# A change to a kernel

A Trainium2 kernel in Tile. Each change is traced through the code before it is run; then its result is given, and at the end why.

## The inputs

From the reference program:

~~~python
kernel_name = 'mk_adaln_d2_jaxref_r8_fb59f9'
~~~

The reference program's inputs, by name, type and shape:

~~~text
L0_attn_x: float32 [32, 256, 128]
L0_attn_w_dk: float32 [128, 128]
L0_attn_b_dk: float32 [128]
L0_attn_w_dv: float32 [128, 128]
L0_attn_b_dv: float32 [128]
L0_attn_w_uk: float32 [128, 128]
L0_attn_b_uk: float32 [128]
L0_attn_w_uv: float32 [128, 128]
L0_attn_b_uv: float32 [128]
L0_attn_w_o: float32 [128, 128]
L0_attn_b_o: float32 [128]
L0_ffn_gate_w: float32 [128, 8]
L0_ffn_w1: float32 [8, 128, 512]
L0_ffn_w2: float32 [8, 512, 128]
L0_ffn_w3: float32 [8, 128, 512]
L0_c: float32 [32, 128]
L0_wmod: float32 [128, 768]
L1_attn_in_proj_w: float32 [512, 128]
L1_attn_out_proj_w: float32 [128, 256]
L1_attn_conv_w_f: float32 [256, 4]
L1_attn_conv_b_f: float32 [256]
L1_attn_x_proj_w_f: float32 [40, 256]
L1_attn_dt_w_f: float32 [256, 8]
L1_attn_dt_b_f: float32 [256]
L1_attn_A_log_f: float32 [256, 16]
L1_attn_D_f: float32 [256]
L1_attn_conv_w_b: float32 [256, 4]
L1_attn_conv_b_b: float32 [256]
L1_attn_x_proj_w_b: float32 [40, 256]
L1_attn_dt_w_b: float32 [256, 8]
L1_attn_dt_b_b: float32 [256]
L1_attn_A_log_b: float32 [256, 16]
L1_attn_D_b: float32 [256]
L1_attn_ln1_g: float32 [128]
L1_attn_ln1_b: float32 [128]
L1_attn_ln_g: float32 [128]
L1_attn_ln_b: float32 [128]
L1_attn_kan_coef: float32 [2, 128, 128, 8]
L1_ffn_gate_w: float32 [128, 8]
L1_ffn_gate_b: float32 [8]
L1_ffn_w1: float32 [8, 128, 512]
L1_ffn_b1: float32 [8, 512]
L1_ffn_w2: float32 [8, 512, 128]
L1_ffn_b2: float32 [8, 128]
L1_c: float32 [32, 128]
L1_wmod: float32 [128, 768]
~~~

## The kernel

This version passes the check below. Parts that the changes do not touch are left out, as marked.

~~~python
import itertools
import math
from contextlib import ExitStack
import numpy as np
import concourse.bacc as bacc
import concourse.bass as bass
import concourse.tile as tile
from concourse import mybir
from concourse.bass_utils import run_bass_kernel_spmd
from concourse.masks import make_identity, make_upper_triangular
F32 = mybir.dt.float32
U32 = mybir.dt.uint32
I32 = mybir.dt.int32
AF = mybir.ActivationFunctionType
ALU = mybir.AluOpType
AX = mybir.AxisListType
PSUM = bass.MemoryType.PSUM
DRAM = bass.MemoryType.DRAM
P = 128
D = 128
T = 256
H = 16
DH = 8
HP = 32
E = 8
FF = 512
NF = FF // P
CAP = 80
LAST = 16
FIRST = 16
FIN_X, FIN_G, FIN_S = D, 2 * D, 3 * D
FIN = 3 * D + 1
CHUNKS = 6 * (4,) + 4 * (2,)
BR = 2 * P
WID = D + 2
WBUF = 3
ROW = 2 * FF + NF * D
DI = 256
NB = DI // P
DS = 16
DTR = 8
DC = 4
CG = P // DS
RG = 32
NQ = RG // CG
GRID = 8
MOD = 6 * D
SA, CA, GA, SB, CB, GB = range(6)
ROUND = 12582912.0
BIG = 1.0e30
MANUAL = {mybir.EngineType.PE, mybir.EngineType.Activation, mybir.EngineType.DVE, mybir.EngineType.Pool}
TURN = 6.283185
COLS = {}
# ... lines 54 to 60 left out
NCOLS = sum(n for _, n in COLS.values())
def body(ctx: ExitStack, tc: tile.TileContext, a: dict, out: bass.AP):
# ... lines 63 to 66 left out
    def pool(stack, name, bufs=1, space=None):
        return stack.enter_context(tc.tile_pool(name=name, bufs=bufs, **({"space": space} if space else {})))
# ... lines 69 to 71 left out
    ident = const.tile([P, P], F32, tag="ident", name="ident")
    make_identity(nc, ident)
    mhalf = const.tile([P, 4], F32, tag="mhalf", name="mhalf")
    nc.gpsimd.memset(mhalf[:], -0.5)
    halfpi = const.tile([P, 1], F32, tag="halfpi", name="halfpi")
    nc.gpsimd.memset(halfpi[:], math.pi / 2)
    cols = const.tile([P, NCOLS], F32, tag="cols", name="cols")
    nc.sync.dma_start(cols[:], a["cols"])
    def col(name, i=0, n=1):
        at = COLS[name][0] + i
        return cols[:, at : at + n]
    iota_e = const.tile([P, E], F32, tag="iota_e", name="iota_e")
# ... lines 84 to 86 left out
    def load_x(ps):
        for p in ps:
            xt = res.tile([P, 4, D], F32, tag=f"x{p}", name=f"x{p}")
            nc.sync.dma_start(xt[:], x_in[:, 4 * p : 4 * p + 4, :])
            xs.append(xt)
    mods = []
    with ExitStack() as st:
        mp = pool(st, "modp", 2)
        mps = pool(st, "modps", 2, PSUM)
        for layer in range(2):
            cT = mp.tile([P, n_b], F32, tag="cT", name="cT")
            nc.sync.dma_start(cT[:], a[f"cT{layer}"])
            wmod = mp.tile([P, MOD], F32, tag="wmod", name="wmod")
            nc.sync.dma_start(wmod[:], a[f"wmod{layer}"])
            load_x(range(1) if layer == 0 else range(1, n_p))
            sc = mp.tile([P, n_b], F32, tag="sc", name="sc")
            nc.scalar.activation(sc[:], cT[:], AF.Silu)
            mod = mp.tile([n_b, MOD], F32, tag="mod", name="mod")
            for half in range(2):
                ps = mps.tile([n_b, MOD // 2], F32, tag="ps", name="ps")
# ... lines 107 to 112 left out
            for which in (GA, GB):
                cut = mod[:, which * D : (which + 1) * D]
                sign = mp.tile([n_b, D], F32, tag="sign", name="sign")
                nc.vector.tensor_scalar(sign[:], cut, 0.0, 2.0, ALU.is_ge, ALU.mult)
                nc.vector.tensor_scalar(sign[:], sign[:], -1.0, None, ALU.add)
                size = mp.tile([n_b, D], F32, tag="size", name="size")
# ... lines 119 to 121 left out
            mod_d = scratch.tile([n_b, MOD], F32, tag=f"mod{layer}", name=f"mod{layer}")
            nc.sync.dma_start(mod_d[:], mod[:])
            mods.append(mod_d)
    def per_row(mod, which, n):
        v = mod[:, :, which * D : (which + 1) * D]
        return v.unsqueeze(2).to_broadcast([P, n, 2, D])
    def tiles(t, n):
        return t.rearrange("p (b t) d -> p b t d", b=n)
    def transposed(ps, src, n):
        for t in range(n):
            nc.tensor.transpose(ps[:, t * P : (t + 1) * P], src[:, t, :], ident[:])
    names, named = itertools.count(), ""
    def over_e(v, n):
        return v.unsqueeze(2).to_broadcast([P, n, E])
    def restart(prefix):
        nonlocal names, named
        names, named = itertools.count(), prefix
    def wide(pl, n=n_t):
        k = f"{named}w{next(names)}"
        return pl.tile([P, n, E], F32, tag=k, name=k)
    def thin(pl, n=n_t):
        k = f"{named}t{next(names)}"
        return pl.tile([P, n], F32, tag=k, name=k)
    def first_max(pl, v, n=n_t):
        m = thin(pl, n)
        nc.vector.tensor_reduce(m[:], v[:], AX.X, ALU.max)
        eq = wide(pl, n)
        nc.vector.tensor_tensor(eq[:], v[:], over_e(m[:], n), ALU.is_equal)
        at = wide(pl, n)
        nc.vector.tensor_scalar(at[:], eq[:], -float(E), float(E), ALU.mult, ALU.add)
        nc.vector.tensor_tensor(at[:], at[:], iota_e[:].unsqueeze(1).to_broadcast([P, n, E]), ALU.add)
        first = thin(pl, n)
        nc.vector.tensor_reduce(first[:], at[:], AX.X, ALU.min)
        nc.vector.tensor_tensor(eq[:], at[:], over_e(first[:], n), ALU.is_equal)
        return m, eq
    upper = const.tile([P, P], F32, tag="upper", name="upper")
    make_upper_triangular(nc, upper[:])
    ones = const.tile([P, P], F32, tag="ones", name="ones")
    nc.gpsimd.memset(ones[:], 1.0)
    def running(pl, bank, hot, n):
        flat_hot = hot[:].rearrange("p t e -> p (t e)")
        ps = bank()[:, : n * E]
        nc.tensor.matmul(ps[:], ones[:], flat_hot, start=True, stop=True)
        k = f"{named}{next(names)}"
        tots = pl.tile([P, E, n], F32, tag=f"tots{k}", name=f"tots{k}")
        nc.vector.tensor_copy(tots[:], ps[:].rearrange("p (t e) -> p e t", e=E))
        cont = pl.tile([P, E, n], F32, tag=f"cont{k}", name=f"cont{k}")
        nc.gpsimd.memset(cont[:], 1.0)
        nc.gpsimd.memset(cont[:, :, 0:1], 0.0)
        so_far = pl.tile([P, E, n], F32, tag=f"sofar{k}", name=f"sofar{k}")
# ... lines 172 to 179 left out
        nc.vector.tensor_tensor(tots[:], so_far[:], tots[:], ALU.subtract)
        ps = bank()[:, : n * E]
        nc.tensor.matmul(ps[:], upper[:], flat_hot, start=True, stop=True)
        return tots, so_far, ps
# ... lines 184 to 186 left out
    rc = pool(layer0, "r_const")
    rh = pool(layer0, "r_h")
    rt = pool(layer0, "r_t")
    rs = pool(layer0, "r_s", 2)
    gate0 = rc.tile([P, E], F32, tag="gate0", name="gate0")
    nc.sync.dma_start(gate0[:], a["gate_w0"])
    room = E * n_tok
    rows_in = scratch.tile([room + BR, WID], F32, tag="rows_in", name="rows_in")
    rows_out = scratch.tile([2 * n_tok, D], F32, tag="rows_out", name="rows_out")
    FILL = 16
    blank = rc.tile([P, FILL, WID], F32, tag="blank", name="blank")
    def blanked(part, parts):
# ... lines 199 to 202 left out
        flat = rows_in[0:room, :].rearrange("(p a k) w -> p a (k w)", p=P, k=FILL)
        ins = nc.scalar.dma_start(
            flat[:, part * n : (part + 1) * n, :],
            blank[:].rearrange("p k w -> p (k w)").unsqueeze(1).to_broadcast([P, n, FILL * WID]),
        )
        blanks.append(ins.ins.name)
        if part == 0:
            nc.scalar.dma_start(rows_in[room:, :].rearrange("(p k) w -> p k w", k=2), blank[:, 0:2, :])
    ids = rc.tile([P, n_t], F32, tag="ids", name="ids")
    nc.gpsimd.iota(ids[:], pattern=[[P, n_t]], base=0, channel_multiplier=1, allow_small_or_imprecise_dtypes=True)
    ids2 = rc.tile([P, n_t], F32, tag="ids2", name="ids2")
    nc.gpsimd.tensor_scalar(ids2[:], ids[:], float(n_tok), None, ALU.add)
    filled = rc.tile([P, E], F32, tag="filled", name="filled")
    nc.gpsimd.iota(
        filled[:], pattern=[[n_tok, E]], base=-1, channel_multiplier=0, allow_small_or_imprecise_dtypes=True
    )
    groups = {"in": [], "out": []}
    sync = mybir.DependencyInfo(mybir.DependencyClass.Sync, mybir.DependencyReason.DATA)
    blanks = []
    spacer = rc.tile([P, 1], F32, tag="spacer", name="spacer")
    def scattered(group, apart=False, **args):
        if apart:
            nc.gpsimd.memset(spacer[:], 0.0)
        ins = nc.gpsimd.indirect_dma_start(in_offset=None, **args).ins
        tc.declare_no_dep(ins, group=group, reason="rows of their own")
        tc.add_to_no_dep_group(group, ins)
        for b in blanks if group == "in" else ():
            tc.add_manual_dep(ins, b, sync, reason="blank rows first")
        groups[group].append(ins.name)
    def reads(group, ins):
        for name in groups[group]:
            tc.add_manual_dep(ins.ins, name, sync, reason="scattered rows")
    def normed(sp, to, src, eps, n=2):
        st6 = sp.tile([P, n, 6], F32, tag=f"st6_{n}", name="st6", bufs=3)
        mv = sp.tile([P, n, 2], F32, tag=f"mv_{n}", name="mv", bufs=3)
# ... lines 238 to 242 left out
        rstd = sp.tile([P, n], F32, tag=f"rstd_{n}", name="rstd", bufs=3)
        off = sp.tile([P, n], F32, tag=f"off_{n}", name="off", bufs=3)
# ... lines 245 to 255 left out
    def routed(first, n_rows, bank, apart):
        n = 2 * n_rows
        k = f"{n}_"
        hs = [rh.tile([P, n, WID], F32, tag=f"h{i}_{n}", name=f"h{i}_{n}") for i in range(2)]
        lg = rt.tile([P, n, E], F32, tag=k + "lg", name="lg")
        for i in range(n // 4):
            p = first // 2 + i
            mod = rs.tile([P, 2, 2 * D], F32, tag="mod", name="mod")
            for j in range(2):
                nc.sync.dma_start(mod[:, j, :], mods[0][2 * p + j, SB * D : (CB + 1) * D].partition_broadcast(P))
            h = hs[0][:, 4 * i : 4 * i + 4, 0:D]
            yield from normed(rs, h, xs[p], 1e-5, 4)
            nc.gpsimd.tensor_tensor(tiles(h, 2), tiles(h, 2), per_row(mod, CB - SB, 2), ALU.mult)
            nc.gpsimd.tensor_tensor(tiles(h, 2), tiles(h, 2), per_row(mod, 0, 2), ALU.add)
            yield
            hT = rs.tile([P, 512], F32, tag="hT", name="hT")
            ps = bank()
            transposed(ps, h, 4)
            nc.scalar.copy(hT[:], ps[:])
            yield
            nc.scalar.copy(hs[1][:, 4 * i : 4 * i + 4, 0:D], h)
            ps = bank()
            for t in range(4):
                nc.tensor.matmul(
# ... lines 280 to 286 left out
        def multiplier(to, m, base):
# ... lines 288 to 294 left out
            nc.vector.tensor_tensor(ex[:], base[:], over_e(m[:], n), ALU.subtract)
            nc.scalar.activation(ex[:], ex[:], AF.Exp)
            nc.vector.tensor_tensor(ex[:], ex[:], far[:], ALU.mult)
            tot = thin(rt, n)
            nc.vector.tensor_reduce(tot[:], ex[:], AX.X, ALU.add)
            nc.vector.reciprocal(to, tot[:])
        of_t = slice(2 * first, 2 * first + n)
        for to, of in zip(hs, (ids, ids2)):
            nc.gpsimd.tensor_copy(to[:, :, D], of[:, of_t])
        m1, hot1 = first_max(rt, lg, n)
        yield
        multiplier(hs[0][:, :, D + 1], m1, lg)
        yield
        rest = wide(rt, n)
# ... lines 309 to 311 left out
        yield
        multiplier(hs[1][:, :, D + 1], m2, rest)
        yield
        hot = wide(rt, n)
        nc.vector.tensor_tensor(hot[:], hot1[:], hot2[:], ALU.add)
        before, so_far, within = running(rt, bank, hot, n)
        nc.vector.tensor_tensor(before[:], before[:], filled[:].unsqueeze(2).to_broadcast([P, E, n]), ALU.add)
        nc.vector.tensor_tensor(filled[:], filled[:], so_far[:, :, n - 1], ALU.add)
        at = wide(rt, n)
# ... lines 321 to 324 left out
        for i, hot_i in enumerate((hot1, hot2)):
# ... lines 326 to 328 left out
            row_u = rt.tile([P, n], U32, tag=f"{k}row{i}", name=f"{k}row{i}")
            nc.vector.tensor_copy(row_u[:], row[:])
            rows_at.append(row_u)
        yield
        for t in range(n):
            for row_u, h in zip(rows_at, hs):
                scattered(
                    "in",
                    apart,
                    out=rows_in[:],
                    out_offset=bass.IndirectOffsetOnAxis(ap=row_u[:, t : t + 1], axis=0),
                    in_=h[:, t, :],
                )
            yield
    behind, banks = [], []
    with ExitStack() as st:
        wa = pool(st, "wa")
# ... lines 346 to 351 left out
        def a_bank():
            return ps_m.tile([P, 512], F32, tag="m", name="m")
        wuk, wuv, wo = (wa.tile([P, D], F32, tag=n, name=n) for n in ("wuk", "wuv", "wo"))
        downs = [wa.tile([P, D], F32, tag=n, name=n) for n in ("wdk", "wdv")]
        for t, n in (*zip(downs, ("w_dk", "w_dv")), (wuk, "w_uk"), (wuv, "w_uv"), (wo, "w_o")):
            nc.sync.dma_start(t[:], a[n])
        rows = wa.tile([P, 3, D], F32, tag="rows", name="rows")
        nc.sync.dma_start(rows[:].rearrange("p a d -> p (a d)"), a["rows"].partition_broadcast(P))
        cosT = wa.tile([P, 2, DH], F32, tag="cosT", name="cosT")
        sinT = wa.tile([P, 2, DH], F32, tag="sinT", name="sinT")
        nc.sync.dma_start(cosT[:], a["cos"][:, 0:2])
        nc.sync.dma_start(sinT[:], a["sin"][:, 0:2])
        w_kv = wa.tile([P, 2, D], F32, tag="w_kv", name="w_kv")
        for i, (down, up, bias) in enumerate(((downs[0], wuk, "b_dk"), (downs[1], wuv, "b_dv"))):
            ps = a_bank()
            nc.tensor.transpose(ps[:, :P], down[:], ident[:])
            downT = wa.tile([P, P], F32, tag=f"downT{i}", name=f"downT{i}")
            nc.vector.tensor_copy(downT[:], ps[:, :P])
# ... lines 370 to 372 left out
            ps = a_bank()
            nc.tensor.matmul(ps[:, :D], col(bias).to_broadcast([P, P]), up[:], start=True, stop=True)
            nc.vector.tensor_tensor(rows[:, i, :], rows[:, i, :], ps[:, :D], ALU.add)
        padded = {}
        for n, bufs in (("q", 4), ("k", 2), ("v", 4)):
            padded[n] = [pads.tile([P, 2, H, HP], F32, tag=f"{n}{i}", name=f"{n}{i}") for i in range(bufs)]
# ... lines 379 to 382 left out
        def pad(n, b):
            return padded[n][b % len(padded[n])]
        cosB = cosT[:].unsqueeze(2).to_broadcast([P, 2, H, DH])
        half = DH // 2
        def rope(to, src):
            turned = sp.tile([P, 2, H, DH], F32, tag="turned", name="turned")
            nc.gpsimd.tensor_tensor(to[:, :, :, 0:DH], src, cosB, ALU.mult)
            for lo, of in ((0, half), (half, 0)):
                nc.gpsimd.tensor_tensor(
                    turned[:, :, :, lo : lo + half],
                    src[:, :, :, of : of + half],
                    sinT[:, :, lo : lo + half].unsqueeze(2).to_broadcast([P, 2, H, half]),
                    ALU.mult,
                )
            nc.gpsimd.tensor_tensor(to[:, :, :, 0:DH], to[:, :, :, 0:DH], turned[:], ALU.add)
        def row_of(b):
            return xs[b // 2][:, 2 * (b % 2) : 2 * (b % 2) + 2, :]
        mod_of, kTs, qTs, qmTs = {}, {}, {}, {}
        def prepared(b):
            q_pad, k_pad, v_pad = (pad(n, b) for n in "qkv")
            mod = mod_of[b] = sp.tile([P, 3 * D], F32, tag="mod", name="mod", bufs=5)
            nc.sync.dma_start(mod[:], mods[0][b, 0 : 3 * D].partition_broadcast(P))
            h = sp.tile([P, 2, D], F32, tag="h", name="h", bufs=3)
# ... lines 406 to 414 left out
            hT = sp.tile([P, T], F32, tag="hT", name="hT")
            nc.scalar.copy(hT[:], ps[:, :T])
            yield
            kk = sp.tile([P, 2, D], F32, tag="kk", name="kk")
# ... lines 419 to 440 left out
        PREPARED = 8
        def heads_transposed(to, *of, g):
            ps = a_bank()
            for i, src in enumerate(of):
                for t in range(2):
                    at = i * T + t * P
                    nc.tensor.transpose(
                        ps[:, at : at + P], src[:, t, 4 * g : 4 * g + 4, :].rearrange("p h d -> p (h d)"), ident[:]
                    )
            nc.scalar.copy(to, ps[:, : len(of) * T].rearrange("p (i t) -> p i t", t=T))
        def turned(b):
            kqT = sp.tile([P, 2, 4, T], F32, tag="kqT", name="kqT", bufs=3)
            kTs[b], qTs[b] = kqT[:, 0], kqT[:, 1]
            for g in range(4):
                heads_transposed(kqT[:, :, g, :], pad("k", b), pad("q", b), g=g)
                yield
                yield
        UNITS_A = 8
        n_s = n_b * UNITS_A
        exs = {}
        def unit(to, k, stationary, moving):
            g, jp = divmod(k % UNITS_A, 2)
            for t in range(2):
                for i in range(2):
                    r = slice(HP * (2 * jp + i), HP * (2 * jp + i + 1))
                    yield to[:, i, t, :], stationary[r, g, t * P : (t + 1) * P], moving[r, g, :]
        def scores(k_e, k_m):
            work = []
            if 0 <= k_e < n_s:
                b = k_e // UNITS_A
                e = exs[k_e] = ps_e.tile([P, 2, 2, T], F32, tag="e", name="e")
                work.append(unit(e, k_e, kTs[b], qmTs[b]))
            found = None
            if 0 <= k_m < n_s:
                b = k_m // UNITS_A
                found = ps_x.tile([P, 2, 2, T], F32, tag="x", name="x")
                work.append(unit(found, k_m, qTs[b], kTs[b]))
            for pair in zip(*work):
                for to, lhs, rhs in pair:
                    nc.tensor.matmul(to, lhs, rhs, start=True, stop=True)
            if 0 <= k_e < n_s:
                ex = sp.tile([P, 2, 2, T], F32, tag="ex", name="ex", bufs=4)
                nc.scalar.activation(ex[:], exs[k_e][:], AF.Exp, scale=1.0 / math.sqrt(DH))
                exs[k_e] = ex
            if found is not None:
                b, i = divmod(k_m, UNITS_A)
                nc.vector.tensor_reduce(
# ... lines 488 to 494 left out
        def weighted(k):
            b, i = divmod(k, UNITS_A)
            g = i // 2
            if g == 0:
                oTs[b] = sp.tile([P, 4, T], F32, tag="oT", name="oT")
            pair = exs.pop(k), exs.pop(k + 1)
            o = ps_y.tile([P, 512], F32, tag="o", name="o")[:, :T]
# ... lines 502 to 512 left out
        def finished(b):
            oT = oTs.pop(b)
            ao = sp.tile([P, 2, D], F32, tag="ao", name="ao")
            for t in range(2):
                ps = a_bank()
                for g in range(4):
                    nc.tensor.transpose(ps[:, g * P : (g + 1) * P], oT[:, g, t * P : (t + 1) * P], ident[:])
                by_head = ps[:].rearrange("p (h d) -> p h d", d=HP)
                inv = sp.tile([P, H], F32, tag="inv", name="inv")
# ... lines 522 to 532 left out
            aoT = sp.tile([P, T], F32, tag="aoT", name="aoT")
# ... lines 534 to 540 left out
            y = sp.tile([P, 2, D], F32, tag="y", name="y")
# ... lines 542 to 551 left out
            nc.gpsimd.tensor_tensor(x, x, y[:], ALU.add)
        starts = list(itertools.accumulate(CHUNKS, initial=0))
        streams = []
        banks.append(a_bank)
        with tc.manual_schedule(engines=MANUAL):
            for s in range(-2 * UNITS_A - PREPARED, n_s + 9 * UNITS_A):
# ... lines 558 to 562 left out
                if s % 2 == 0 and 0 <= m < n_s:
                    b_m, g = m // UNITS_A, m % UNITS_A // 2
                    if g == 0:
                        qmTs[b_m] = sp.tile([P, 4, T], F32, tag="qmT", name="qmT")
                    heads_transposed(qmTs[b_m][:, g : g + 1, :], pad("q", b_m), g=g)
                b_p, i_p = divmod(s + 2 * UNITS_A + PREPARED, UNITS_A)
                if i_p == 0 and b_p < n_b:
                    streams.append(prepared(b_p))
                if i == 0 and 0 <= b + 2 < n_b:
                    streams.append(turned(b + 2))
                if i == 1 and 0 <= b - 1 < n_b:
                    streams.append(finished(b - 1))
                if i == 2 and b - 2 in range(4):
                    blanked(b - 2, 4)
                last = b >= n_b - 1
                if i == (0 if last else 2) and b - 1 in starts[1:-1]:
                    c = starts.index(b - 1) - 1
                    behind.append(routed(starts[c], CHUNKS[c], lambda: banks[-1](), True))
                streams[:] = [w for w in streams if next(w, w) is not w]
                for _ in range(0 if s >= n_s else 2 if last or len(behind) > 1 else 1):
                    if behind and next(behind[0], behind) is behind:
                        behind.pop(0)
                if s > n_s + UNITS_A + 1 and not streams:
                    break
    state_space = ctx.enter_context(ExitStack())
    wc = state_space.enter_context(tc.tile_pool(name="wc", bufs=1, side="right"))
    kept = {}
    def weights_kept():
        out_w = wc.tile([P, NB, D], F32, tag="out_w", name="out_w")
        nc.sync.dma_start(out_w[:], a["out_wT"].rearrange("(n p) e -> p n e", p=P))
        in_w = wc.tile([P, 2 * DI], F32, tag="in_w", name="in_w")
        nc.sync.dma_start(in_w[:], a["in_wT"])
        taps = wc.tile([P, 2, NB, DC, P], F32, tag="taps", name="taps")
        nc.sync.dma_start(taps[:].rearrange("p d n c k -> p (d n c k)"), a["conv_rows"].partition_broadcast(P))
        for d in range(2):
            for n in range(NB):
                ins = nc.gpsimd.tensor_tensor(
                    taps[:, d, n],
                    taps[:, d, n],
                    in_w[:, n * P : (n + 1) * P].unsqueeze(1).to_broadcast([P, DC, P]),
                    ALU.mult,
                )
                tc.add_manual_dep(ins.ins, groups["out"][-1], sync, reason="not in front of the first blocks")
        xp = wc.tile([P, 2, NB, 4 * DS], F32, tag="xp", name="xp")
        dt_w = wc.tile([DTR + 1, 2, DI], F32, tag="dt_w", name="dt_w")
        for d in range(2):
            nc.sync.dma_start(xp[:, d], a["xpT"][d].rearrange("(n p) r -> p n r", p=P))
            nc.sync.dma_start(dt_w[:, d], a["dt_wT"][d])
        coef = wc.tile([P, 2, GRID, D], F32, tag="coef", name="coef")
        for i in range(2):
            nc.sync.dma_start(coef[:, i], a["coefT"][i].rearrange("k i j -> i k j"))
        gate1 = wc.tile([P, E], F32, tag="gate1", name="gate1")
        nc.sync.dma_start(gate1[:], a["gate_w1"])
        spread = wc.tile([P, NQ, CG, DS], F32, tag="spread", name="spread")
        nc.sync.dma_start(spread[:].rearrange("p q c s -> p (q c s)"), a["spread"])
        gather = wc.tile([P, NQ, RG], F32, tag="gather", name="gather")
        nc.sync.dma_start(gather[:].rearrange("p q c -> p (q c)"), a["gather"])
        a_neg = wc.tile([P, 2 * NB, DS], F32, tag="a_neg", name="a_neg")
        flat_a = a_neg[:].rearrange("p i s -> p (i s)")
        nc.scalar.activation(flat_a, col("A_log", 0, 2 * NB * DS), AF.Exp)
        nc.vector.tensor_scalar(flat_a, flat_a, -1.0, None, ALU.mult)
        spread_a = wc.tile([P, 2 * NB, NQ, CG, DS], F32, tag="spread_a", name="spread_a")
        skip = wc.tile([P, 2 * NB, P], F32, tag="skip", name="skip")
        for i in range(2 * NB):
            nc.vector.tensor_tensor(
                spread_a[:, i].rearrange("p q c s -> p (q c) s"),
                spread[:].rearrange("p q c s -> p (q c) s"),
                a_neg[:, i, :].unsqueeze(1).to_broadcast([P, NQ * CG, DS]),
                ALU.mult,
            )
            nc.vector.tensor_scalar(skip[:, i, :], ident[:], col("D", i), None, ALU.mult)
        das = [wc.tile([P, 4 * T + 1], F32, tag=f"da{i}", name=f"da{i}") for i in range(3)]
        for t in das:
            nc.gpsimd.memset(t[:, :: T], 0.0)
        behind = wc.tile([4 * DS, 1], F32, tag="behind", name="behind")
        nc.vector.tensor_copy(behind[:], ident[: 4 * DS, DTR : DTR + 1])
        bc_d = scratch.tile([n_b, 2, CG, DS, 2 * T], F32, tag="bc_d", name="bc_d")
        turn = wc.tile([P, 2], F32, tag="turn", name="turn")
        nc.vector.tensor_scalar(turn[:, 0:1], col("ln_g"), 1.0 / (2 * math.pi), None, ALU.mult)
        nc.vector.tensor_scalar(turn[:, 1:2], col("ln_b"), 1.0 / (2 * math.pi), None, ALU.mult)
        rounds = wc.tile([P, 2], F32, tag="rounds", name="rounds")
        nc.gpsimd.memset(rounds[:, 0:1], ROUND)
        nc.gpsimd.memset(rounds[:, 1:2], -ROUND)
        kept.update(locals())
    with ExitStack() as st:
# ... lines 648 to 653 left out
        iota_p = bc.tile([P, 1], F32, tag="iota_p", name="iota_p")
        nc.gpsimd.iota(iota_p[:], pattern=[[0, 1]], base=0, channel_multiplier=1, allow_small_or_imprecise_dtypes=True)
        iota_k = bc.tile([P, n_blocks], F32, tag="iota_k", name="iota_k")
# ... lines 657 to 659 left out
        empty = bc.tile([P, E], F32, tag="empty", name="empty")
# ... lines 661 to 663 left out
        banks.append(lambda: ps_m.tile([P, 512], F32, tag="m", name="m"))
        behind.append(routed(starts[-2], CHUNKS[-1], banks[-1], False))
        for _ in range(4):
            next(behind[-1])
        while behind:
            behind[:] = [w for w in behind if next(w, w) is not w]
        restart("k")
        blocks = thin(bc, E)
        nc.vector.tensor_tensor(blocks[:], filled[:], empty[:], ALU.subtract)
        nc.vector.tensor_scalar(blocks[:], blocks[:], 1.0 / BR, 0.5 - 0.5 / BR, ALU.mult, ALU.add)
        nc.vector.tensor_scalar(blocks[:], blocks[:], ROUND, None, ALU.add)
        nc.vector.tensor_scalar(blocks[:], blocks[:], -ROUND, None, ALU.add)
        upto = thin(bc, E)
        nc.vector.tensor_tensor_scan(upto[:], ones[:, :E], blocks[:], 0.0, ALU.mult, ALU.add)
        past = wide(bc, n_blocks)
        nc.vector.tensor_tensor(
# ... lines 680 to 684 left out
        of = thin(bc, n_blocks)
        nc.vector.tensor_reduce(of[:], past[:], AX.X, ALU.add)
        nc.vector.tensor_tensor(past[:], past[:], blocks[:].unsqueeze(1).to_broadcast([P, n_blocks, E]), ALU.mult)
        at = thin(bc, n_blocks)
        nc.vector.tensor_reduce(at[:], past[:], AX.X, ALU.add)
# ... lines 690 to 693 left out
        at_u = bc.tile([P, n_blocks], U32, tag="at_u", name="at_u")
# ... lines 695 to 698 left out
        same = thin(bc, n_blocks)
        nc.vector.tensor_tensor(same[:, WBUF:], of[:, WBUF:], of[:, : n_blocks - WBUF], ALU.is_equal)
        nc.vector.scalar_tensor_tensor(
            w_at[:, WBUF:], same[:, WBUF:], float(2 * E * P), w_at[:, WBUF:], ALU.mult, ALU.add
        )
        w_u = bc.tile([P, n_blocks], U32, tag="w_u", name="w_u")
        nc.vector.tensor_copy(w_u[:], w_at[:])
        ws = [bc.tile([P, ROW], F32, tag=f"w{i}", name=f"w{i}") for i in range(WBUF)]
        two_rows = rows_in[:].rearrange("(r k) w -> r (k w)", k=2)
        def block(j, sure):
            w = ws[j % WBUF]
            nc.gpsimd.indirect_dma_start(
                out=w[:],
# ... lines 712 to 714 left out
                bounds_check=E * P - 1,
                oob_is_err=False,
            )
            h = bp.tile([P, 2, WID], F32, tag="h", name="h", bufs=5)
# ... lines 719 to 725 left out
            to_u = bp.tile([P, 2], U32, tag="to_u", name="to_u", bufs=5)
            nc.vector.tensor_copy(to_u[:], h[:, :, D])
            ps = ps_m.tile([P, 512], F32, tag="m", name="m")
            for t in range(2):
                nc.tensor.transpose(ps[:, t * P : (t + 1) * P], h[:, t, 0:D], ident[:])
            hT = bp.tile([P, BR], F32, tag="hT", name="hT")
            nc.vector.tensor_copy(hT[:], ps[:, :BR])
            g = bp.tile([P, NF, BR], F32, tag="g", name="g")
            for half in range(2):
                cut = slice(half * NF // 2, (half + 1) * NF // 2)
                pa = ps_h.tile([P, NF // 2, BR], F32, tag="pa", name="pa")
                pb = ps_h.tile([P, NF // 2, BR], F32, tag="pb", name="pb")
# ... lines 738 to 743 left out
            po = ps_o.tile([P, 512], F32, tag="po", name="po")
            o = op.tile([P, 2, D], F32, tag="o", name="o")
            for t in range(2):
# ... lines 747 to 757 left out
                args = dict(
# ... lines 759 to 761 left out
                    bounds_check=2 * n_tok - 1,
                    oob_is_err=False,
                )
                if sure:
                    scattered("out", **args)
                else:
                    nc.gpsimd.indirect_dma_start(in_offset=None, **args)
        n_sure = 2 * n_tok // BR + E // 2
        more_f = bc.tile([1, 1], F32, tag="more_f", name="more_f")
        nc.vector.tensor_scalar(more_f[:], upto[0:1, E - 1 : E], float(n_sure), None, ALU.is_gt)
        more = bc.tile([1, 1], I32, tag="more", name="more")
        nc.vector.tensor_copy(more[:], more_f[:])
        any_more = nc.values_load(more[:], min_val=0, max_val=1)
        for j in range(n_sure):
            if j == n_blocks // 4:
                weights_kept()
            block(j, True)
        with tc.If(any_more > 0):
            for j in range(n_sure, n_blocks):
                block(j, False)
    layer0.close()
    fin_d = scratch.tile([n_b * T, FIN], F32, tag="fin_d", name="fin_d")
    count_d = scratch.tile([n_t * E, P], F32, tag="count_d", name="count_d")
# ... lines 785 to 788 left out
    lg = route.tile([P, 2 * LAST, E], F32, tag="lg1", name="lg1")
    gate_b = route.tile([P, E], F32, tag="gate_b", name="gate_b")
    nc.sync.dma_start(gate_b[:], a["gate_b1"].partition_broadcast(P))
    chosen = route.tile([P, E, n_t], F32, tag="chosen", name="chosen")
    rt = pool(ctx, "d_rt")
    def choose(c, bank):
# ... lines 795 to 802 left out
        nc.vector.tensor_tensor(pr[:], pr[:], over_e(top[:], n), ALU.subtract)
        nc.scalar.activation(pr[:], pr[:], AF.Exp)
        yield
        tot = thin(rt, n)
# ... lines 807 to 811 left out
        _, hot = first_max(rt, pr, n)
        flat_hot = hot[:].rearrange("p t e -> p (t e)")
        yield
        ps = bank()
        nc.tensor.matmul(ps[:, : n * E], ones[:], flat_hot, start=True, stop=True)
        tots = rt.tile([P, E, n], F32, tag="tots", name="tots")
# ... lines 818 to 821 left out
        upto = rt.tile([P, E, n], F32, tag="upto", name="upto")
# ... lines 823 to 833 left out
        before = rt.tile([P, n, E], F32, tag="before", name="before")
# ... lines 835 to 846 left out
        counts = rt.tile([P, P], F32, tag="counts", name="counts")
        nc.vector.tensor_copy(counts[:], ps[:, :P])
        nc.sync.dma_start(count_d[c * n * E : (c + 1) * n * E, :], counts[:])
    def last_norm(b, x, vector, sp, one, bank, gate1):
# ... lines 851 to 854 left out
        h2 = one.tile([P, 2, D], F32, tag="h2", name="h2")
# ... lines 856 to 862 left out
        h2T = one.tile([P, T], F32, tag="h2T", name="h2T")
# ... lines 864 to 870 left out
        at = 2 * b % (2 * LAST)
        nc.vector.tensor_copy(lg[:, at : at + 2, :].rearrange("p t e -> p (t e)"), ps[:, : 2 * E])
    place = route.tile([P, 1], F32, tag="place", name="place")
    nc.gpsimd.iota(place[:], pattern=[[0, 1]], base=0, channel_multiplier=1, allow_small_or_imprecise_dtypes=True)
    in_tile = route.tile([P, E], F32, tag="in_tile", name="in_tile")
    at_u = route.tile([P, E], U32, tag="at_u", name="at_u")
    flag = route.tile([1, 2], F32, tag="flag", name="flag")
    left = route.tile([1, 1], I32, tag="left", name="left")
    apart_of = route.tile([P, 1], F32, tag="apart", name="apart")
    def tile_of_places(pl, n):
        cmp = pl.tile([P, E, n], F32, tag="cmp", name="cmp")
        nc.vector.tensor_scalar(cmp[:], chosen[:, :, :n], place[:], None, ALU.is_le)
        nc.vector.tensor_reduce(in_tile[:], cmp[:], AX.X, ALU.add)
        at = pl.tile([P, E], F32, tag="at", name="at")
        nc.vector.tensor_scalar(at[:], in_tile[:], float(n - 1), float(E), ALU.min, ALU.mult)
        nc.vector.tensor_tensor(at[:], at[:], iota_e[:], ALU.add)
        nc.vector.tensor_copy(at_u[:], at[:])
    def expert(pl, e, w1, w2, b2, bank, po_bank, n, table=None, apart=False):
        counts = pl.tile([P, P], F32, tag="counts_of", name="counts_of")
# ... lines 890 to 896 left out
        token = pl.tile([P, 1], F32, tag="token", name="token")
        to_u = pl.tile([P, 1], U32, tag="to_u", name="to_u")
        of_u = pl.tile([P, 1], U32, tag="of_u", name="of_u")
# ... lines 900 to 908 left out
        of = pl.tile([P, FIN], F32, tag="fin", name="fin")[:CAP]
# ... lines 910 to 918 left out
        dT = pl.tile([P, CAP], F32, tag="dT", name="dT")
# ... lines 920 to 924 left out
        g = pl.tile([P, NF, CAP], F32, tag="g", name="g")
# ... lines 926 to 939 left out
        y = pl.tile([P, D], F32, tag="y", name="y")[:CAP]
# ... lines 941 to 946 left out
        ins = nc.gpsimd.indirect_dma_start(
            out=out_rows,
            out_offset=bass.IndirectOffsetOnAxis(ap=to_u[:CAP], axis=0),
            in_=y,
            in_offset=None,
            bounds_check=n * P - 1,
# ... lines 953 to 955 left out
        tc.declare_no_dep(ins, group=group, reason="rows of their own")
        tc.add_to_no_dep_group(group, ins)
        for name in stored:
            tc.add_manual_dep(ins, name, sync, reason="behind the residual's rows")
    def weights_of(pl, e):
        w1 = pl.tile([P, FF], F32, tag="w1", name="w1")
        nc.sync.dma_start(w1[:], a["w1_1"][e])
        w2 = pl.tile([P, NF, D], F32, tag="w2", name="w2")
        nc.sync.dma_start(w2[:], a["w2_1"][e].rearrange("(c f) d -> f c d", f=P))
        b2 = pl.tile([P, D], F32, tag="b2", name="b2")
        nc.sync.dma_start(b2[:], a["b2"][e].partition_broadcast(P))
        return w1, w2, b2
    cont = route.tile([P, E, LAST], F32, tag="cont", name="cont")
    nc.gpsimd.memset(cont[:], 1.0)
    nc.gpsimd.memset(cont[:, :, 0:1], 0.0)
    with ExitStack() as st:
# ... lines 972 to 979 left out
        y_bank = ps_y.tile([P, 2, T], F32, tag="y", name="y")
        m_bank = ps_m.tile([P, 2 * T], F32, tag="m", name="m")
        def bank():
            return m_bank
        (out_w, in_w, taps, xp, dt_w, coef, gate1, spread, gather, spread_a, skip, das, behind, bc_d, turn, rounds) = (
            kept[n] for n in ("out_w", "in_w", "taps", "xp", "dt_w", "coef", "gate1", "spread", "gather", "spread_a", "skip", "das", "behind", "bc_d", "turn", "rounds")
        )
        EXP_LN, SILU_SIN = "natural_log_exp_and_others", "silu_and_others"
        loaded = []
        def table(which):
            if loaded[-1:] != [which]:
                nc.scalar.preload_act_table_set(which)
                loaded.append(which)
        def vector_of(mod, i):
            return mod[:, i * D : (i + 1) * D].unsqueeze(1).to_broadcast([P, 2, D])
        def row_of(b):
            return xs[b // 2][:, 2 * (b % 2) : 2 * (b % 2) + 2, :]
        ready, szs = {}, {}
        def front(b):
            x = row_of(b)
            of_two = sp.tile([P, 2, 2, D], F32, tag="of_two", name="of_two", bufs=1)
# ... lines 1001 to 1003 left out
            gb = sp.tile([P, D], F32, tag="gb0", name="gb0", bufs=1)
            nc.sync.dma_start(gb[:], mods[0][b, GB * D : (GB + 1) * D].partition_broadcast(P))
            mod = sp.tile([P, 2 * D], F32, tag="mod_a", name="mod_a", bufs=1)
# ... lines 1007 to 1012 left out
            h = sp.tile([P, 2, D], F32, tag="h", name="h", bufs=5)
# ... lines 1014 to 1017 left out
            o = one.tile([P, 2, D], F32, tag="o", name="o")
# ... lines 1019 to 1021 left out
            oT = one.tile([P, T], F32, tag="oT", name="oT")
            nc.scalar.activation(oT[:], ps, AF.Identity, scale=col("ln1_g"), bias=col("ln1_b"))
            yield
            sz = szs[b] = sp.tile([P, NB, T], F32, tag="sz", name="sz", bufs=3)
# ... lines 1026 to 1033 left out
            xc = sp.tile([P, 2, NB, T], F32, tag="xc", name="xc", bufs=3)
# ... lines 1035 to 1049 left out
            xd = sp.tile([4 * DS, 2, T], F32, tag="xd", name="xd")
            bc = sp.tile([P, 2, 2, T], F32, tag="bc", name="bc")
# ... lines 1052 to 1074 left out
            dt = sp.tile([P, 2, NB, T], F32, tag="dt", name="dt")
            u = sp.tile([P, 2, NB, T], F32, tag="u", name="u")
# ... lines 1077 to 1096 left out
        def gate(b):
            table(SILU_SIN)
            nc.scalar.activation(szs[b][:], szs[b][:], AF.Silu)
            yield
        FRONT_AT = (
# ... lines 1102 to 1104 left out
        GATE_AT = -9.5
        def closing(b, x, h, w):
            some = GRID // 4
            mod = sp.tile([P, 4 * D], F32, tag="mod_b", name="mod_b", bufs=1)
            nc.sync.dma_start(mod[:, :D], mods[1][b, GA * D : GA * D + D].partition_broadcast(P))
            turned = []
            for half in range(2):
                r = one.tile([P, GRID // 2, T], F32, tag=f"r{half}", name=f"r{half}")
                m = one.tile([P, GRID // 2, T], F32, tag=f"mag{half}", name=f"mag{half}")
                turned += [(r[:, i : i + some, :], m[:, i : i + some, :]) for i in (0, some)]
            yield
            sums_of = ps_u.tile([P, 2, 2, T], F32, tag="ub", name="ub")
# ... lines 1117 to 1143 left out
        def back(b, h, ys):
# ... lines 1145 to 1158 left out
            om = one.tile([P, 2, D], F32, tag="om", name="om")
# ... lines 1160 to 1164 left out
            w = one.tile([P, T], F32, tag="w", name="w")
# ... lines 1166 to 1171 left out
            for half in range(2):
                r = one.tile([P, GRID // 2, T], F32, tag=f"r{half}", name=f"r{half}")
                m = one.tile([P, GRID // 2, T], F32, tag=f"mag{half}", name=f"mag{half}")
# ... lines 1175 to 1192 left out
            mod = sp.tile([P, 4 * D], F32, tag="mod_b", name="mod_b", bufs=1)
# ... lines 1194 to 1225 left out
        PLACES_AT = 68
        EXPERTS_AT = [16 * e + at for e in range(4, E + 4) for at in (6, 8.5, 10, 13.5, 17.5, 19.5)]
        EXPERTS_AT.append(16 * (E + 4) + 6)
        BACK_AT = (
# ... lines 1230 to 1232 left out
        EARLY_AT = (
            19, 20.5, 22, 24.5, 25.5, 26.5, 27, 28, 29.5, 30, 30.5, 31, 31.5, 32, 33, 33.5, 35, 36.5, 38, 38.5,
        )
        BEHIND_AT = (
            19.5, 20.5, 21, 21.5, 22.5, 23, 23.5, 24, 24.5, 25, 25.5, 26, 26.5, 27, 28, 28.5, 30, 31.5, 32.5, 33,
        )
        CLOSING_AT = (19, 19.5, 20, 20.5, 21, 21.5, 22, 22.5, 23)
        UNITS = 2 * NB * 2 * 2
        PER_Y = UNITS // (2 * NB)
        n_u = n_b * UNITS
        class Unit:
            def __init__(self, k):
                self.b, i = divmod(k, UNITS)
                self.d, self.n = i // (NB * PER_Y), i // PER_Y % NB
                self.da = das[k % 3][:, self.d : self.d + 4 * T]
                qs, rows = divmod(i % PER_Y, 2)
                self.groups = [(j, 2 * rows + j, p, 2 * qs + p) for p in range(2) for j in range(2)]
            def spreads(self, to, w, of):
                d, n = self.d, self.n
                for j, r, p, q in self.groups:
                    of_r = slice(r * RG, (r + 1) * RG)
                    yield to[:, j, p, :], w[of_r, q].rearrange("p c s -> p (c s)"), of[of_r, d, n, :]
        live = {}
        sums = {}
        def spread_out(k_a, k_u):
            work = []
            if 0 <= k_a < n_u:
                e = live[k_a] = Unit(k_a)
                e.arg = ps_a.tile([P, 2, 2, T], F32, tag="arg", name="arg")
                work.append(list(e.spreads(e.arg, spread_a[:, e.d * NB + e.n], ready[e.b][3])))
            if 0 <= k_u < n_u:
                v = live[k_u]
                v.ub = ps_u.tile([P, 2, 2, T], F32, tag="ub", name="ub")
# ... lines 1266 to 1270 left out
        def decay(k):
            e = live[k]
            inner = slice(1, T) if e.d == 0 else slice(0, T - 1)
            nc.scalar.activation(
                e.da.rearrange("p (g t) -> p g t", t=T)[:, :, inner],
                e.arg[:].rearrange("p i j t -> p (i j) t")[:, :, inner],
                AF.Exp,
            )
        def by_b(k):
            e = live[k]
            by_four = e.ub[:].rearrange("p i j t -> p (i j) t")
            b_of = ready[e.b][5][:, 0, e.d, :].unsqueeze(1).to_broadcast([P, 4, T])
            nc.vector.tensor_tensor(by_four, by_four, b_of, ALU.mult)
        def scanned(k):
            e = live[k]
            step = 1 if e.d == 0 else -1
            e.hs = big.tile([P, 4, T], F32, tag="hs", name="hs")
            nc.vector.tensor_tensor_scan(
                e.hs[:].rearrange("p g t -> p (g t)")[:, ::step],
                e.da[:, ::step],
                e.ub[:].rearrange("p i j t -> p (i j t)")[:, ::step],
                0.0,
                ALU.mult,
                ALU.add,
            )
        def by_c(k):
            e = live[k]
            c_of = ready[e.b][5][:, 1, e.d, :].unsqueeze(1).to_broadcast([P, 4, T])
            nc.gpsimd.tensor_tensor(e.hs[:], e.hs[:], c_of, ALU.mult)
        def gathered(k):
# ... lines 1301 to 1312 left out
            for i in range(4):
                for of in pair:
# ... lines 1315 to 1322 left out
                    )
        def first_places(bank):
            n = 2 * FIRST
            tile_of_places(few, n)
            nc.vector.tensor_reduce(flag[:, 0:1], chosen[0:1, :, n - 1], AX.X, ALU.min)
            nc.vector.tensor_scalar(flag[:, 1:2], flag[:, 0:1], float(CAP), None, ALU.is_lt)
            nc.vector.tensor_copy(left[:], flag[:, 1:2])
            yield
            for e in range(E):
                yield from expert(few, e, *weights_of(few, e), bank, bank, n, table=table, apart=True)
        gated = {}
        streams = []
        def gate_y(i):
            b, at = divmod(i, 2 * NB)
            if at == 0:
                gated[b] = one.tile([P, 2, NB, T], F32, tag="ys", name="ys")
            d, n = divmod(at, NB)
            nc.vector.tensor_tensor(gated[b][:, d, n, :], sums.pop(i)[:], ready[b][1][:, n, :], ALU.mult)
            if at == 2 * NB - 1:
                streams.append((b, UNITS * b, back(b, ready.pop(b)[0], gated.pop(b)), list((BACK_AT, EARLY_AT, BEHIND_AT, CLOSING_AT)[max(0, b - n_b + 4)])))
        with tc.manual_schedule(engines=MANUAL):
            started = 0
            def steps(at):
                for stream in sorted(streams, key=lambda w: w[0]):
                    _, first, work, slots = stream
                    if slots and at == first + slots[0]:
                        slots.pop(0)
                        if next(work, work) is work or not slots:
                            streams.remove(stream)
                if at + 2 < n_u:
                    table(EXP_LN)
# ... lines 1354 to 1377 left out
    with tc.If(missing > 0), ExitStack() as st:
# ... lines 1379 to 1381 left out
        def a_bank():
            return ps_m.tile([P, 512], F32, tag="m", name="m")
        gate_w = wd.tile([P, E], F32, tag="gate_w", name="gate_w")
        nc.sync.dma_start(gate_w[:], a["gate_w1"])
        for b in range(FIRST, n_b):
            mod = sp.tile([P, 4 * D], F32, tag="mod", name="mod")
            nc.sync.dma_start(mod[:], mods[1][b, GA * D : (GB + 1) * D].partition_broadcast(P))
            x = xs[b // 2][:, 2 * (b % 2) : 2 * (b % 2) + 2, :]
            def vector(i):
                return mod[:, (i - GA) * D : (i - GA + 1) * D].unsqueeze(1).to_broadcast([P, 2, D])
# ... lines 1392 to 1401 left out
def laid_out(v):
    def w(name):
        return np.asarray(v[name])
    def along(*arrays):
        return [np.ascontiguousarray(x.reshape(-1, P, *x.shape[1:]).swapaxes(0, 1)).reshape(P, -1) for x in arrays]
# ... lines 1407 to 1424 left out
    def table(x):
        x = x.astype(np.float32).reshape(T // P, P, DH).swapaxes(0, 1)
        return np.ascontiguousarray(np.concatenate([x, x], axis=1))
    arrays = {
# ... lines 1429 to 1463 left out
        "spread": np.repeat(np.tile(np.eye(RG, dtype=np.float32), (P // RG, 1)), DS, axis=1),
# ... lines 1465 to 1480 left out
def program(arrays):
    nc = bacc.Bacc("TRN2", target_bir_lowering=False, num_devices=1)
    given = {
        n: nc.dram_tensor(f"in_{n}", x.shape, mybir.dt.from_np(x.dtype), kind="ExternalInput").ap()
        for n, x in arrays.items()
    }
    out = nc.dram_tensor("out", arrays["x"].shape, F32, kind="ExternalOutput").ap()
    with tile.TileContext(nc) as tc, ExitStack() as ctx:
        body(ctx, tc, given, out)
    return nc
def kernel(**inputs):
    arrays = laid_out(inputs)
    nc = program(arrays)
    r = run_bass_kernel_spmd(nc, [{f"in_{n}": x for n, x in arrays.items()}], core_ids=[0])
    return r.results[0]["out"]
~~~

## The check

Each version is built for the chip and then run in the instruction-level simulator with its race detector on. The run must end, and the outputs must be finite and agree with the reference within bounds. A version can fail by a data race, a semaphore race, a deadlock, NaN or inf, wrong values, a read of memory that it has not written, or a refusal by the build. The simulator fills memory that was never written with NaN and refuses most reads of bytes that still belong to an earlier tile. Tile gives a tile its slot at its first write; tiles of one tag take their slots in the order in which the code first writes them, while other ready work may be reordered; a deadlock over slots is found when the kernel is built.

## Change 1, to the kernel above

~~~diff
--- before.py
+++ after.py
@@ -253,10 +253,10 @@
             )
             if t % 2 == 1:
                 yield
-    def routed(first, n_rows, bank, apart):
+    def routed(first, n_rows, bank, apart, own=""):
         n = 2 * n_rows
-        k = f"{n}_"
-        hs = [rh.tile([P, n, WID], F32, tag=f"h{i}_{n}", name=f"h{i}_{n}") for i in range(2)]
+        k = f"{n}{own}_"
+        hs = [rh.tile([P, n, WID], F32, tag=f"h{i}_{k}", name=f"h{i}_{k}") for i in range(2)]
         lg = rt.tile([P, n, E], F32, tag=k + "lg", name="lg")
         for i in range(n // 4):
             p = first // 2 + i
@@ -587,6 +587,8 @@
     state_space = ctx.enter_context(ExitStack())
     wc = state_space.enter_context(tc.tile_pool(name="wc", bufs=1, side="right"))
     kept = {}
+    def later(ins):
+        tc.add_manual_dep(ins.ins, groups["out"][-1], sync, reason="not in front of the first blocks")
     def weights_kept():
         out_w = wc.tile([P, NB, D], F32, tag="out_w", name="out_w")
         nc.sync.dma_start(out_w[:], a["out_wT"].rearrange("(n p) e -> p n e", p=P))
@@ -602,7 +604,7 @@
                     in_w[:, n * P : (n + 1) * P].unsqueeze(1).to_broadcast([P, DC, P]),
                     ALU.mult,
                 )
-                tc.add_manual_dep(ins.ins, groups["out"][-1], sync, reason="not in front of the first blocks")
+                later(ins)
         xp = wc.tile([P, 2, NB, 4 * DS], F32, tag="xp", name="xp")
         dt_w = wc.tile([DTR + 1, 2, DI], F32, tag="dt_w", name="dt_w")
         for d in range(2):
@@ -619,7 +621,7 @@
         nc.sync.dma_start(gather[:].rearrange("p q c -> p (q c)"), a["gather"])
         a_neg = wc.tile([P, 2 * NB, DS], F32, tag="a_neg", name="a_neg")
         flat_a = a_neg[:].rearrange("p i s -> p (i s)")
-        nc.scalar.activation(flat_a, col("A_log", 0, 2 * NB * DS), AF.Exp)
+        later(nc.scalar.activation(flat_a, col("A_log", 0, 2 * NB * DS), AF.Exp))
         nc.vector.tensor_scalar(flat_a, flat_a, -1.0, None, ALU.mult)
         spread_a = wc.tile([P, 2 * NB, NQ, CG, DS], F32, tag="spread_a", name="spread_a")
         skip = wc.tile([P, 2 * NB, P], F32, tag="skip", name="skip")
@@ -630,7 +632,7 @@
                 a_neg[:, i, :].unsqueeze(1).to_broadcast([P, NQ * CG, DS]),
                 ALU.mult,
             )
-            nc.vector.tensor_scalar(skip[:, i, :], ident[:], col("D", i), None, ALU.mult)
+            later(nc.vector.tensor_scalar(skip[:, i, :], ident[:], col("D", i), None, ALU.mult))
         das = [wc.tile([P, 4 * T + 1], F32, tag=f"da{i}", name=f"da{i}") for i in range(3)]
         for t in das:
             nc.gpsimd.memset(t[:, :: T], 0.0)
@@ -662,11 +664,14 @@
             empty[:], pattern=[[n_tok, E]], base=-1, channel_multiplier=0, allow_small_or_imprecise_dtypes=True
         )
         banks.append(lambda: ps_m.tile([P, 512], F32, tag="m", name="m"))
-        behind.append(routed(starts[-2], CHUNKS[-1], banks[-1], False))
-        for _ in range(4):
-            next(behind[-1])
-        while behind:
-            behind[:] = [w for w in behind if next(w, w) is not w]
+        last_rows = routed(starts[-2], CHUNKS[-1], banks[-1], False, "last")
+        for step in range(12):
+            next(last_rows)
+            if step > 3:
+                behind[:] = [w for w in behind if next(w, w) is not w]
+        for w in behind:
+            for _ in w:
+                pass
         restart("k")
         blocks = thin(bc, E)
         nc.vector.tensor_tensor(blocks[:], filled[:], empty[:], ALU.subtract)
@@ -705,16 +710,22 @@
         nc.vector.tensor_copy(w_u[:], w_at[:])
         ws = [bc.tile([P, ROW], F32, tag=f"w{i}", name=f"w{i}") for i in range(WBUF)]
         two_rows = rows_in[:].rearrange("(r k) w -> r (k w)", k=2)
-        def block(j, sure):
-            w = ws[j % WBUF]
+        def weights_of_block(j):
             nc.gpsimd.indirect_dma_start(
-                out=w[:],
+                out=ws[j % WBUF][:],
                 out_offset=None,
                 in_=a["moe0"],
                 in_offset=bass.IndirectOffsetOnAxis(ap=w_u[:, j : j + 1], axis=0),
                 bounds_check=E * P - 1,
                 oob_is_err=False,
             )
+        weights_of_block(0)
+        for _ in last_rows:
+            pass
+        def block(j, sure):
+            w = ws[j % WBUF]
+            if j > 0:
+                weights_of_block(j)
             h = bp.tile([P, 2, WID], F32, tag="h", name="h", bufs=5)
             got = nc.gpsimd.indirect_dma_start(
                 out=h[:].rearrange("p t w -> p (t w)"),
~~~

### Trace

1. The diff, hunk by hunk.
- Hunk 1: `routed` gains `own`; `k` becomes `f"{n}{own}_"`; tags of `hs` (pool `rh`, bufs 1), `lg` and `row_u` (pool `rt`, bufs 1) follow `k`.
- Hunk 2: helper `later` wraps the manual Sync edge onto `groups["out"][-1]`.
- Hunk 3: the `taps` multiply calls `later`; same edge as before.
- Hunk 4: the `a_neg` Exp on ScalarE gains that edge.
- Hunk 5: the four `skip` writes on VectorE gain that edge.
- Hunk 6: the last `routed` runs with `own="last"` for 12 steps, the others advance from step 4 and are then drained; it is no longer in `behind`.
- Hunk 7: the weight gather becomes `weights_of_block`; block 0's gather and the rest of `last_rows` are traced before the blocks.

2. Sizes. `CHUNKS` sums to 24 + 8 = 32 rows; `starts` = 0, 4, ..., 24, 26, 28, 30, 32; `starts[-2]` = 30, `CHUNKS[-1]` = 2, so n = 4, one trip of `for i in range(n // 4)`, p = 15. New tags: `h0_4last_`, `h1_4last_` at 4 × 130 × 4 = 2080 bytes each, `4last_lg` 128 bytes, two `row` tiles of 16 bytes. About 4.3 KiB more per partition. The total cannot be formed from the printed lines; a refusal for space is possible but not shown.

3. Count the yields of `last_rows`. `normed` yields on `if t % 2 == 1` (visible in the diff context): with n = 4, t = 1 and t = 3, two yields. Lines 238 to 242 and 245 to 252 are left out and may hold more. Printed yields: 2 in `normed`, one after the two modulations (3), one after `nc.scalar.copy(hT[:], ps[:])` (4), after `first_max` (5), after the first `multiplier` (6), after line 311 (7), after the second `multiplier` (8), after the `rows_at` loop (9), then four in the scatter loop (10 to 13). Lines 280 to 286, 321 to 324 and 326 to 328 are left out and may add yields. At least 13 yields exist, so 12 calls of `next` raise no StopIteration.

4. Is `filled` updated before `blocks` reads it? The update `nc.vector.tensor_tensor(filled[:], filled[:], so_far[:, :, n - 1], ALU.add)` sits after printed yield 8. It is traced within 12 calls provided no more than 11 yields precede it, that is at most 3 hidden ones. With 4 or more hidden, `blocks` would miss the last 4 tiles' counts. The printed lines give 8, so `blocks[:] = filled - empty` is traced after the update. By the printed lines the question closes; the hidden count is the residual doubt.

5. What remains after call 12? With h hidden yields before the `rows_at` yield, that yield is number 9 + h. For h = 0, three scatter trips are traced early and t = 3 later. For h = 3, call 12 ends exactly at the `rows_at` yield and all four scatter trips come in `for _ in last_rows`. In each of these cases only `scattered` calls remain, which allocate no `thin` or `wide` tile, so `restart("k")` cannot rename anything in the remainder.

6. Do all scatters enter `groups["in"]` before a block reads `rows_in`? `for _ in last_rows: pass` runs before the first `block(j, True)`, and `for w in behind: for _ in w: pass` runs earlier still. `scattered` appends each name at trace time, so the group is complete when the gather `got` is traced. The line that applies `reads` to it is left out and unchanged.

7. Interleaving on `filled` between streams. The pair `before += filled` and `filled += so_far` has no yield between them, so each chunk takes its base and advances the counter in one traced piece. Whichever chunk comes first, row ranges per expert stay disjoint and contiguous. Each row carries its destination id in column D from `ids`/`ids2`, so the order of chunks does not alter the result.

8. Shared tags in bufs-1 pools. Before, the last chunk shared `h{i}_4`, `4_lg`, `4_row{i}` with the chunk at row 28; now it has its own, which removes slot waits. `thin`, `wide` and `running` tags come from the global `names`/`named`; a `restart` inside `routed` would lie in lines left out. Does the new pacing move the last stream against the others? Old: 4 solo calls, then each round advances the older streams first and the last stream after them. New: calls 1 to 4 solo, then at step 4 call 5 followed by one step of the others. Old order: L1-4, B1, L5, B2, L6. New order: L1-4, L5, B1, L6, B2. The last stream moves ahead by one position. If both streams drew the same counter tags at overlapping lifetimes, a slot deadlock could appear at build; the printed lines show a counter that only increases between restarts, giving distinct tags, so no such overlap follows from them.

9. Shared rotating tags. `rs` has bufs 2 (`mod`, `hT`), `normed` tiles bufs 3. The last stream finishes with `mod` by yield 3 and writes `hT` at yield 4, reading it in the `lg` matmuls in the next segment, now one position earlier than before. PSUM tag `m`: each `ps = bank()` printed is written and consumed within a segment (`transposed` then `nc.scalar.copy(hT[:], ps[:])`). The `within` bank is consumed in lines left out ahead of the `rows_at` yield. No longer lifetime is introduced by the shift.

10. `weights_of_block(0)`. It reads `w_u[:, 0:1]`, written by `nc.vector.tensor_copy(w_u[:], w_at[:])` just above, and writes `ws[0]`. `block(0)` skips the gather through `if j > 0`; j = 1, 2 fill `ws[1]`, `ws[2]`; j = 3 refills `ws[0]` as before. Each block index gets exactly one gather, including those under `tc.If`, where j ≥ `n_sure` > 0. The gather is traced before the remaining scatters; it depends on VectorE index work, which depends on `filled`, not on the remaining scatters. No cycle forms.

11. `later` edges. `weights_kept()` is called at `j == n_blocks // 4`, after earlier blocks have appended to `groups["out"]`, so `[-1]` exists. The named scatter belongs to block j − 1, traced earlier, and its inputs come from instructions traced before `weights_kept`. Nothing it needs reads `a_neg` or `skip`. This region is outside `manual_schedule`, and even in strict trace order the edges point backwards. `ins.ins` is used on builder results elsewhere (`nc.gpsimd.tensor_tensor`, `nc.scalar.dma_start`). The edges only delay; `a_neg` is still written before the `-1.0` multiply reads it through tracked dependencies.

12. Weighing. No certain fault shows in the printed lines. Possible ones, in the order met: 4.3 KiB extra SBUF at build; a slot cycle from the one-position shift; a `filled` read ahead of the update if more than 3 hidden yields precede it. The riskiest new access is `blocks` reading `filled[:]` after only 12 steps, closed by the update following printed yield 8, with the scatter remainder closed by `for _ in last_rows: pass`. The forecast is a pass.

Verdict before the run: it passes the check (chance of passing: 72 in 100).

### Result

The version passed the check. It also gave the right result on a Trainium2 chip.

## Why change 1 passed

A near version deadlocked:

~~~text
DeadlockException: Deadlock detected!
Tile cont4_19_10515 (needed by I-10516, InstMemset from kernel.py::169) is waiting for a slot of tag 'cont4_19' (without tag= or offset=, a tile's tag is its name) of pool 'r_t' (bufs=1); all of that tag's slots are held by cont4_19_10395.
Tile h0_4_10341 (needed by I-10434, InstTensorCopy from kernel.py::303) is waiting for a slot of tag 'h0_4' (without tag= or offset=, a tile's tag is its name) of pool 'r_h' (bufs=1); all of that tag's slots are held by h0_4_10142.
[cut]
~~~

From that version to this one:

~~~diff
--- before.py
+++ after.py
@@ -254,8 +254,8 @@
             if t % 2 == 1:
                 yield
-    def routed(first, n_rows, bank, apart):
+    def routed(first, n_rows, bank, apart, own=""):
         n = 2 * n_rows
-        k = f"{n}_"
-        hs = [rh.tile([P, n, WID], F32, tag=f"h{i}_{n}", name=f"h{i}_{n}") for i in range(2)]
+        k = f"{n}{own}_"
+        hs = [rh.tile([P, n, WID], F32, tag=f"h{i}_{k}", name=f"h{i}_{k}") for i in range(2)]
         lg = rt.tile([P, n, E], F32, tag=k + "lg", name="lg")
         for i in range(n // 4):
@@ -665,5 +665,5 @@
         )
         banks.append(lambda: ps_m.tile([P, 512], F32, tag="m", name="m"))
-        last_rows = routed(starts[-2], CHUNKS[-1], banks[-1], False)
+        last_rows = routed(starts[-2], CHUNKS[-1], banks[-1], False, "last")
         for step in range(12):
             next(last_rows)
~~~

The easiest break was slot sharing in the bufs-1 pools `r_h` and `r_t`. The last chunk and the chunks at rows 24, 26 and 28 all have n = 4. The change paces `last_rows` on its own and leaves its closing scatters, the readers that release `hs`, until after `weights_of_block(0)`; the message does not show that this delay is part of the deadlock. By the message, a tile waits while every slot of its tag is held.

The protecting lines are `k = f"{n}{own}_"`, `tag=f"h{i}_{k}"` and the argument `"last"`. They give the last chunk's `hs`, `lg` and `row_u` tiles tags that no other chunk uses.

Without them the near version had `h0_4_10341` waiting on `h0_4_10142` and `cont4_19_10515` waiting on `cont4_19_10395`. The tag `cont4_19` is `f"cont{k}"` with `named` equal to `4_`, so a left-out line of `routed` likely calls `restart(k)`; `own` then renames the `thin`, `wide` and `running` tiles too. The message is cut and does not name the chunks; likely they are the last chunk and an older n = 4 chunk, each waiting on work of the other. That deadlock is found at build and gives no program.

The original kernel shares these tags as well. It was likely protected by its pacing, which stepped `behind` with the older streams first and ran every stream to its end before `blocks`.

The trace in hindsight. The forecast was right. Step 8's opening decided it: the last chunk has its own tags. The same step closed the `thin`, `wide` and `running` tags on a wrong ground, "a counter that only increases between restarts, giving distinct tags": the near version's message shows two tiles under `cont4_19`, so the counter repeats between chunks, and likely only `own` separates them. Step 2's tiles sum to 4320 bytes, which is 4.2 KiB and not the 4.3 KiB of steps 2 and 12, and the sum likely omits those renamed tiles. Step 12 ranked the `filled` read above slot sharing, which is what broke the near version. Steps 3 to 6 and 9 rested on left-out lines. The result settles the space doubt and the slot cycle. It shows that `blocks` was large enough for these inputs, which agrees with the `filled` update falling within 12 steps but does not count the left-out yields.

To carry over. When a change re-paces one of several interleaved generators that allocate from bufs-1 pools, list every tag they share, including tags built from a counter or prefix. For each, check that the re-paced generator has its own tag or that the holder's last reader does not depend on the waiter.
